# A change to a kernel

A Trainium2 kernel in raw Bass. Each change is traced through the code before it is run; then its result is given, and at the end why.

## The inputs

From the reference program:

~~~python
kernel_name = 'mk_adj_resnorm_d2_adj_r2_12f4eb'
_drawn_inputs = setup_inputs
def setup_inputs(seed: int=0):
    np.random.seed(seed)
    _w = jnp.asarray
    def _rec_inputs():
        import jax
        import jax.numpy as jnp
        _gk = jax.random.key(seed)
        x = -0.0002928 + 1 * jax.random.normal(jax.random.fold_in(_gk, 1), (16, 512, 256), jnp.float32)
        _w = (1.0 + jnp.arange(512, dtype=jnp.float32)) ** (-0.5)
        _w = _w / _w.mean()
        _pij = jnp.clip(0.0078125 * _w[:, None] * _w[None, :], 0.0, 1.0)
        _a = jax.random.uniform(jax.random.fold_in(_gk, 2), (16, 512, 512)) < _pij
        _a = jnp.logical_or(_a, jnp.eye(512, dtype=bool))
        _af = _a.astype(jnp.float32)
        _af = _af * jax.random.uniform(jax.random.fold_in(_gk, 3), (16, 512, 512), jnp.float32, 0.05, 1)
        adj = _af
        return (x, adj)
    x, adj = _rec_inputs()
    def _L0_gnn_setup():
        import jax, jax.numpy as jnp
        import numpy as np
        N = 4096
        F = 256
        C = 256
        key = jax.random.key(seed)
        k1, k2, k3 = jax.random.split(key, 3)
        X = jax.random.normal(k1, (1, N, F), dtype=jnp.float32)
        A = jax.random.uniform(k2, (1, N, N), dtype=jnp.float32)
        kernel = jax.random.normal(k3, (F, C), dtype=jnp.float32) * (1.0 / np.sqrt(F))
        bias = jnp.zeros((C,), dtype=jnp.float32)
        return {'X': X, 'A': A, 'kernel': kernel, 'bias': bias}
    _L0_gnn_all = _L0_gnn_setup()
    _L0_gnn_in = {k: v for k, v in _L0_gnn_all.items() if k in ('kernel', 'bias')}
    del _L0_gnn_all
    def _L1_gnn_setup():
        import jax, jax.numpy as jnp
        import numpy as np
        B, N, DIN, DOUT, K = (4, 1024, 256, 256, 3)
        key = jax.random.key(seed)
        ks = jax.random.split(key, 8)
        X = jax.random.normal(ks[0], (B, N, DIN), dtype=jnp.float32)
        A = jax.random.uniform(ks[1], (B, N, N), dtype=jnp.float32)
        Wv = jax.random.normal(ks[2], (DIN, DOUT), dtype=jnp.float32) * 0.02
        bv = jax.random.normal(ks[3], (DOUT,), dtype=jnp.float32) * 0.02
        aw = jax.random.normal(ks[4], (2 * DOUT, 1), dtype=jnp.float32) * 0.05
        ab = jax.random.normal(ks[5], (1,), dtype=jnp.float32) * 0.05
        Wk = jax.random.normal(ks[6], (K, DIN, DOUT), dtype=jnp.float32) * 0.02
        bk = jax.random.normal(ks[7], (K, DOUT), dtype=jnp.float32) * 0.02
        return {'X': X, 'A': A, 'Wv': Wv, 'bv': bv, 'aw': aw, 'ab': ab, 'Wk': Wk, 'bk': bk}
    _L1_gnn_all = _L1_gnn_setup()
    _L1_gnn_in = {k: v for k, v in _L1_gnn_all.items() if k in ('Wv', 'bv', 'aw', 'ab', 'Wk', 'bk')}
    del _L1_gnn_all
    return {'x': x, 'adj': adj, 'L0_gnn_kernel': _L0_gnn_in['kernel'], 'L0_gnn_bias': _L0_gnn_in['bias'], 'L1_gnn_Wv': _L1_gnn_in['Wv'], 'L1_gnn_bv': _L1_gnn_in['bv'], 'L1_gnn_aw': _L1_gnn_in['aw'], 'L1_gnn_ab': _L1_gnn_in['ab'], 'L1_gnn_Wk': _L1_gnn_in['Wk'], 'L1_gnn_bk': _L1_gnn_in['bk']}
def setup_inputs(seed=0):
    import zlib
    import numpy as np
    out = dict(_drawn_inputs(seed))
    spreads = {'L0_gnn_bias': (0.0, 0.1)}
    factors = {'L1_gnn_Wv': 2.96, 'L1_gnn_bv': 8.0, 'L1_gnn_aw': 3.019}
    for name, (base, spread) in spreads.items():
        noise = np.random.default_rng([zlib.crc32(name.encode()), seed]).standard_normal(out[name].shape)
        drawn = base * np.exp(spread * noise) if base else spread * noise
        out[name] = jnp.asarray(drawn.astype(out[name].dtype))
    for name, factor in factors.items():
        out[name] = (out[name] * factor).astype(out[name].dtype)
    return out
~~~

## The kernel

This version passes the check below. Parts that the changes do not touch are left out, as marked.

~~~python
from contextlib import ExitStack
import concourse.bass as bass
from concourse import mybir
F32 = mybir.dt.float32
F32R = mybir.dt.float32r
ALU = mybir.AluOpType
ACT = mybir.ActivationFunctionType
AX_X = mybir.AxisListType.X
P = 128
SLOPE = 0.2
NORM_EPS = 1e-5
SUM_EPS = 1e-12
def graph_layers(nc, x, adj, adj_t, kern, bias, wv, bv, aw, ab, wk, bk, out):
    G, N, F = x.shape
    NB = N // P
# ... lines 16 to 23 left out
    out_rows = out.rearrange("g (b p) f -> (g b) p f", p=P)
    def graph_of(rows, t):
        return rows[bass.ds(t, NB), :, :].rearrange("b p f -> p b f")
    with ExitStack() as ctx:
        def sb(name, shape, dt=F32):
            return ctx.enter_context(nc.sbuf_tensor(name, shape, dt))
        def sem(name):
            return ctx.enter_context(nc.semaphore(name))
        agg_ps = [ctx.enter_context(nc.psum_tensor(f"agg_ps{f}", [P, N], F32)) for f in range(FB)]
        ring = [ctx.enter_context(nc.psum_tensor(f"ring{i}", [P, 512], F32)) for i in range(NB)]
        turn_ps = [ctx.enter_context(nc.psum_tensor(f"turn_ps{f}", [P, N], F32)) for f in range(FB)]
        target_ps = turn_ps[0]
        def spare_ps(i):
            return agg_ps[i // 2][:, (i % 2) * F:(i % 2 + 1) * F]
        w2s_hi, w2s_lo = sb("w2s_hi", [P, FB, NE], F32R), sb("w2s_lo", [P, FB, NE], F32R)
        w1_hi, w1_lo = sb("w1_hi", [P, FB, F], F32R), sb("w1_lo", [P, FB, F], F32R)
        w0_hi, w0_lo = sb("w0_hi", [P, FB, F], F32R), sb("w0_lo", [P, FB, F], F32R)
        kern_hi, kern_lo = sb("kern_hi", [P, FB, F], F32R), sb("kern_lo", [P, FB, F], F32R)
        bias0 = sb("bias0", [P, F])
        bias1 = sb("bias1", [P, F])
# ... lines 44 to 46 left out
        minus_half = sb("minus_half", [P, NB])
        a_t = [sb(f"a_t{k}", [P, NB, N]) for k in range(2)]
        a_nat = sb("a_nat", [P, NB, N])
        xin = [sb(f"xin{k}", [P, NB, F]) for k in range(2)]
        ah_hi, ah_lo = sb("ah_hi", [P, NB, N], F32R), sb("ah_lo", [P, NB, N], F32R)
        diag = sb("diag", [P, NB, P])
        deg = sb("deg", [P, NB])
        deg1 = sb("deg1", [P, NB])
        dh = [sb(f"dh{k}", [P, NB]) for k in range(2)]
        xd_hi, xd_lo = sb("xd_hi", [P, NB, F], F32R), sb("xd_lo", [P, NB, F], F32R)
        y_hi, y_lo = sb("y_hi", [P, FB, N], F32R), sb("y_lo", [P, FB, N], F32R)
        h0 = sb("h0", [P, NB, F])
        r0 = sb("r0", [P, NB, F])
        x1 = [sb(f"x1_{k}", [P, NB, F]) for k in range(2)]
        x1t_hi, x1t_lo = sb("x1t_hi", [P, FB, N], F32R), sb("x1t_lo", [P, FB, N], F32R)
# ... lines 62 to 64 left out
        u0 = sb("u0", [P, NB, F])
        u1 = sb("u1", [P, NB, F])
        v2_hi, v2_lo = sb("v2_hi", [P, NB, NE], F32R), sb("v2_lo", [P, NB, F], F32R)
        exp_a = sb("exp_a", [P, NB, N])
        exp_b = sb("exp_b", [P, NB, N])
        s_hi, s_lo = sb("s_hi", [P, NB, N], F32R), sb("s_lo", [P, NB, N], F32R)
        row_sum = sb("row_sum", [P, NB])
        row_inv = sb("row_inv", [P, NB])
# ... lines 73 to 79 stand in the diff
        var_eps = [sb(f"var_eps{k}", [P, NB]) for k in range(2)]
        rstd = [sb(f"rstd{k}", [P, NB]) for k in range(2)]
        shift = [sb(f"shift{k}", [P, NB]) for k in range(2)]
        pace = sb("pace", [P, 1])
# ... lines 84 to 89 left out
        bv_rep = exp_b[:, 3, 0:F]
        dots = exp_b[:, 3, F:2 * F]
        bk_rep = h1[:, 0:3, :]
# ... lines 93 to 99 left out
        ld_nat = sem("ld_nat")
        out_free = sem("out_free")
# ... lines 102 to 113 left out
        sv1_done = sem("sv1_done")
# ... lines 115 to 119 left out
        u1_done = sem("u1_done")
        u0_done = sem("u0_done")
        x1_done = sem("x1_done")
        exp_done = sem("exp_done")
# ... lines 124 to 129 stand in the diff
        r0_done = sem("r0_done")
        stat0_done = sem("stat0_done")
        agr0_done = sem("agr0_done")
        eps0_done = sem("eps0_done")
        shift0_done = sem("shift0_done")
# ... lines 135 to 140 left out
        sum_done = sem("sum_done")
        inv_done = sem("inv_done")
        v1_done = sem("v1_done")
        v1_lo_done = sem("v1_lo_done")
        h1_done = sem("h1_done")
        r1_done = sem("r1_done")
        stat1_done = sem("stat1_done")
        agr1_done = sem("agr1_done")
        eps1_done = sem("eps1_done")
        shift1_done = sem("shift1_done")
        deg_done = sem("deg_done")
        deg1_done = sem("deg1_done")
        dh_done = sem("dh_done")
        diag_done = sem("diag_done")
        s_done = sem("s_done")
        low_done = sem("low_done")
        ah_lo_done = sem("ah_lo_done")
        u0_bias_done = sem("u0_bias_done")
        rstd0_done = sem("rstd0_done")
        rstd1_done = sem("rstd1_done")
# ... lines 161 to 164 left out
        def diagonal(tensor, width):
            full = tensor[:, 0, 0:P]
            return bass.AP(full.tensor, full.offset, [list(full.ap[0]), [width + P, NB], [1, P]])
# ... lines 168 to 170 left out
        def _(sp):
            def load_x(t, k):
                sp.dma_start(xin[k][:, :, :], graph_of(x_rows, t)).then_inc(ld_x[k], 16)
            def load_nat(t):
                sp.dma_start(a_nat[:, :, :], graph_of(adj_rows, t)).then_inc(ld_nat, 16)
            def load_at_block(t, k, j):
                sp.dma_start(a_t[k][:, j, :], adj_t_rows[bass.ds(t + j, 1), :, :].rearrange("b p f -> p (b f)"))\
# ... lines 178 to 181 left out
            def store(t):
                sp.wait_ge(out_done, t + 4)
                sp.dma_start(graph_of(out_rows, t), y_out[:, :, :]).then_inc(out_free, 16)
            def ahead(t, k):
                sp.wait_ge(x1_done, t + 4)
                load_x(t + 8, k)
                sp.wait_ge(deg_done, t + 8)
                load_nat(t + 8)
                for j in range(NB):
                    sp.wait_ge(s_done, t + j + 1)
                    load_at_block(t + 8, k, j)
            def load_weights(dst, w, landed):
                sp.dma_start(dst, w.rearrange("(f p) n -> p f n", p=P)).then_inc(landed, 16)
# ... lines 195 to 199 left out
            load_weights(w2s_raw[:, :, 0:F], wk[2], ld_w)
            load_weights(w1_raw, wk[1], ld_w)
            load_weights(w0_raw, wk[0], ld_w)
            sp.wait_ge(deg_done, 4)
# ... lines 204 to 206 left out
            ahead(0, 0)
            with sp.Fori(4, 4 * (G - 4) - 3, 8) as t0:
                for half in range(2):
                    t = t0 + 4 * half
# ... lines 211 to 219 stand in the diff
                for n, (l_hi, l_lo, r_hi, r_lo) in enumerate(terms):
                    pe.matmul(dst[:, 0:r_hi.shape[-1]], l_hi, r_hi, start=(start and n == 0), stop=False)
                    pe.matmul(dst[:, 0:r_lo.shape[-1]], l_hi, r_lo, start=False, stop=False)
                    last = pe.matmul(dst[:, 0:r_hi.shape[-1]], l_lo, r_hi, start=False,
                                     stop=(stop and n == len(terms) - 1))
                return last
            def aggregate(t, between=None, early=False):
                pe.wait_ge(ah_lo_done, t + 4)
                pe.wait_ge(xd_lo_done, t + 4)
                for f in range(FB):
                    if not early:
                        pe.wait_ge(u0_done, t - 8 + FS * (f + 1))
                    cols = slice(f * P, (f + 1) * P)
                    terms = [(xd_hi[:, j, cols], xd_lo[:, j, cols], ah_hi[:, j, :], ah_lo[:, j, :])
                             for j in range(NB)]
                    if f == 0:
                        three_passes(agg_ps[f], terms[:1], stop=False)
                        if between:
                            between()
                        last = three_passes(agg_ps[f], terms[1:], start=False)
                    else:
                        last = three_passes(agg_ps[f], terms)
                    last.then_inc(agg_done, FS)
            def times_kernel(t, first=False):
                pe.wait_ge(y_lo_done, t + 4)
                for i in range(NB):
                    if not first:
                        pe.wait_ge(u1_done, t - 4 + i + 1)
                    rows = slice(i * P, (i + 1) * P)
                    three_passes(ring[i], [(y_hi[:, f, rows], y_lo[:, f, rows], kern_hi[:, f, :], kern_lo[:, f, :])
                                           for f in range(FB)]).then_inc(kern_done, 1)
            def turn_x1(t, k, first=False):
                pe.wait_ge(x1_done, t + 4)
                for f in range(FB):
                    if not first:
                        pe.wait_ge(exp_done if f == 0 else x1t_lo_done, t)
                    for i in range(NB):
                        last = pe.transpose(turn_ps[f][:, i * P:(i + 1) * P], x1[k][:, i, f * P:(f + 1) * P],
                                            ident[:, :])
                    last.then_inc(turn_done, FS)
            def x1_rows(f, i):
                rows = slice(i * P, (i + 1) * P)
                return x1t_hi[:, f, rows], x1t_lo[:, f, rows]
            def times_w2(t, first=False):
                pe.wait_ge(x1t_lo_done, t + 4)
                for i in range(NB):
                    pe.wait_ge(h0_done if first else h1_done, (t + 4 if first else t) - 4 + i + 1)
                    three_passes(ring[i], [(*x1_rows(f, i), w2s_hi[:, f, :], w2s_lo[:, f, :]) for f in range(FB)])\
                        .then_inc(u2_done, 1)
            def times_w1(t):
                for i in range(NB):
                    pe.wait_ge(v2_lo_done, t + i + 1)
                    three_passes(ring[i], [(*x1_rows(f, i), w1_hi[:, f, :], w1_lo[:, f, :]) for f in range(FB)])\
                        .then_inc(uw1_done, 1)
            def times_w0(t, last=False):
                pe.wait_ge(y_lo_done, t + 4 if last else t + 8)
                for i in range(NB):
                    three_passes(spare_ps(i), [(*x1_rows(f, i), w0_hi[:, f, :], w0_lo[:, f, :]) for f in range(FB)])\
                        .then_inc(uw0_done, 1)
            def spread_targets(t):
                pe.wait_ge(score_done, t + 4)
                for i in range(NB):
                    last = pe.transpose(target_ps[:, i * P:(i + 1) * P],
                                        score[:, i, 1:2].to_broadcast([P, P]), ident[:, :])
                last.then_inc(target_done, 4)
            def times_s_v2(t):
                for i in range(NB):
                    pe.wait_ge(h0_done, t + 4 + i + 1)
                    rows = slice(i * P, (i + 1) * P)
                    for j in range(NB):
                        if i == 0:
                            pe.wait_ge(s_lo_done, t + j + 1)
                        done = three_passes(ring[i], [(s_hi[:, j, rows], s_lo[:, j, rows], v2_hi[:, j, :],
                                                       v2_lo[:, j, :])], start=(j == 0), stop=(j == NB - 1))
                    done.then_inc(sv2_done, 1)
            def times_s_v2_by_source(t):
                for j in range(NB):
                    pe.wait_ge(s_lo_done, t + j + 1)
                    for i in range(NB):
                        if j == 0:
                            pe.wait_ge(u1_done, t + i + 1)
                        rows = slice(i * P, (i + 1) * P)
                        done = three_passes(ring[i], [(s_hi[:, j, rows], s_lo[:, j, rows], v2_hi[:, j, :], v2_lo[:, j, :])],
# ... lines 303 to 320 stand in the diff
                if last:
                    times_w0(t, last)
                    times_s_v2_by_source(t)
# ... lines 324 to 339 stand in the diff
                for half in range(2):
                    graph(t0 + 4 * half, 1 - half)
            graph(4 * (G - 1), 1, last=True)
        @block.scalar
        def _(act):
            def high_adj(t, k, first=False):
                act.wait_ge(ld_at[k], loaded_at(k, t))
# ... lines 347 to 355 stand in the diff
                act.wait_ge(ld_x[k], loaded(k, t))
                act.wait_ge(dh_done, t + 4)
                if not first:
                    act.wait_ge(agg_done, t)
                for i in range(NB):
                    act.activation(xd_hi[:, i, :], xin[k][:, i, :], ACT.Copy, scale=dh[k][:, i:i + 1])\
# ... lines 362 to 369 left out
            def high_v2(t):
                for i in range(NB):
                    act.wait_ge(score_done, t + i + 1)
                    act.activation(v2_hi[:, i, 0:F], ring[i][:, 0:F], ACT.Copy).then_inc(v2_hi_done, 1)
            def take_u1(t, i):
                act.wait_ge(uw1_done, t + i + 1)
                act.activation(u1[:, i, :], ring[i][:, 0:F], ACT.Copy).then_inc(u1_done, 1)
# ... lines 377 to 379 left out
            def norm_x1(t, k, i):
                if i == 0:
                    act.wait_ge(shift0_done, t + 4)
                act.activation(x1[k][:, i, :], r0[:, i, :], ACT.Identity, scale=rstd[0][:, i:i + 1],
                               bias=shift[0][:, i:i + 1]).then_inc(x1_done, 1)
            def exps(t, j):
# ... lines 386 to 389 left out
                act.activation(exp_b[:, j, :], target_ps[:, :], ACT.Exp, bias=sj_slope[:, j:j + 1], scale=SLOPE)\
                   .then_inc(exp_done, 1)
            def high_s(t, j):
                act.wait_ge(s_done, t + j + 1)
                act.activation(s_hi[:, j, :], exp_b[:, j, :], ACT.Copy).then_inc(s_hi_done, 1)
# ... lines 395 to 406 stand in the diff
                for j in range(NB - 1):
                    exps(t, j)
                if not last:
                    high_y(t + 4, 0)
# ... lines 411 to 419 stand in the diff
                high_s(t, 3)
                take_u1(t, 3)
                if ahead:
                    row_sums(t + 8)
# ... lines 424 to 426 left out
                if not last:
                    norm_x1(t + 4, 1 - k, 0)
                high_v1(t, 2, 1)
                if not last:
                    norm_x1(t + 4, 1 - k, 1)
                high_v1(t, 3, 1)
                take_u0(t, 0)
                if not last:
                    norm_x1(t + 4, 1 - k, 2)
                take_u0(t, 1)
                if not last:
                    norm_x1(t + 4, 1 - k, 3)
# ... lines 439 to 450 stand in the diff
            high_xd(0, 0, first=True)
            high_y(0, 0)
            row_sums(4)
# ... lines 454 to 461 stand in the diff
                for half in range(2):
                    graph(t0 + 4 * half, 1 - half)
# ... lines 464 to 471 stand in the diff
                for i in range(first_block, first_block + 2):
                    dve.wait_ge(xd_hi_done, t + i + 1)
                    dve.scalar_tensor_tensor(xd_lo[:, i, :], xin[k][:, i, :], dh[k][:, i:i + 1],
                                             xd_hi[:, i, :].bitcast(F32), ALU.mult, ALU.subtract)\
                       .then_inc(xd_lo_done, 1)
            def low_y(t, f):
                dve.wait_ge(y_hi_done, t + FS * (f + 1))
                dve.tensor_tensor(y_lo[:, f, :], agg_ps[f][:, :], y_hi[:, f, :].bitcast(F32), ALU.subtract)\
                   .then_inc(y_lo_done, FS)
            def layer0_out(t, k, i):
                dve.wait_ge(kern_done, t + i + 1)
                dve.scalar_tensor_tensor(h0[:, i, :], ring[i][:, 0:F], dh[k][:, i:i + 1], bias0[:, :],
                                         ALU.mult, ALU.add).then_inc(h0_done, 1)
            def residual0(t, k, i):
                dve.wait_ge(h0_done, t + i + 1)
                dve.scalar_tensor_tensor(r0[:, i, :], h0[:, i, :], 0.0, xin[k][:, i, :],
                                         ALU.max, ALU.add).then_inc(r0_done, 1)
# ... lines 489 to 503 stand in the diff
                    dve.tensor_tensor(x1t_lo[:, f, :], turn_ps[f][:, :], x1t_hi[:, f, :].bitcast(F32), ALU.subtract)\
                       .then_inc(x1t_lo_done, FS)
            def take_v2(t):
                for s in range(NB + 1):
                    if s == NB:
                        source_scores(t)
                    if s < NB:
                        dve.wait_ge(u2_done, t + s + 1)
                        dve.tensor_copy(score[:, s, :], ring[s][:, S_J:S_I + 1]).then_inc(score_done, 1)
                    if s >= 1:
                        i = s - 1
                        dve.wait_ge(v2_hi_done, t + i + 1)
                        dve.tensor_tensor(v2_lo[:, i, :], ring[i][:, 0:F], v2_hi[:, i, 0:F].bitcast(F32),
                                          ALU.subtract).then_inc(v2_lo_done, 1)
            def source_scores(t):
                dve.wait_ge(score_done, t + 4)
                dve.tensor_scalar(sj[:, :], score[:, :, 0], score_bias[:, 0:1], None, ALU.add).then_inc(sj_done, 2)
                dve.tensor_scalar(sj_slope[:, :], score[:, :, 0], score_bias[:, 0:1], SLOPE, ALU.add, ALU.mult)\
# ... lines 522 to 525 left out
            def low_s(t, j):
                dve.wait_ge(s_hi_done, t + j + 1)
                dve.tensor_tensor(s_lo[:, j, :], exp_b[:, j, :], s_hi[:, j, :].bitcast(F32), ALU.subtract)\
                   .then_inc(s_lo_done, 1)
            def sum_rows(t, i):
# ... lines 531 to 539 stand in the diff
                                         ALU.mult, ALU.add).then_inc(v1_done, 1)
            def low_v1(t, i, n):
                dve.wait_ge(v1_hi_done, t + i + n)
                dve.tensor_tensor(v1_lo[:, i:i + n, :], v1[:, i:i + n, :], v1_hi[:, i:i + n, :].bitcast(F32),
                                  ALU.subtract).then_inc(v1_lo_done, n)
            def make_h1(t, i):
                dve.wait_ge(sv1_done, t + i + 1)
# ... lines 547 to 579 stand in the diff
                larger_exp(t, 3)
# ... lines 581 to 590 stand in the diff
                    layer0_out(t + 4, 1 - k, 0)
                low_s(t, 3)
                if not last:
# ... lines 594 to 601 left out
                    sum_rows(t, 0)
                    residual0(t + 4, 1 - k, 3)
                    invert_rows(t, 0)
                    layer0_stats(t + 4, 2)
                    make_v1(t, 0)
                    layer0_stats(t + 4, 3)
                    sum_rows(t, 1)
                    moments(t + 4, 0, stat0_done, agr0_done)
# ... lines 610 to 654 stand in the diff
            dve.tensor_copy(ah_hi[:, :, :], a_t[0][:, :, :]).then_inc(ah_hi_done, 4)
# ... lines 656 to 663 stand in the diff
            dve.wait_ge(diag_done, 4)
            dve.tensor_tensor(diagonal(ah_lo, N), diag[:, :, :], diagonal(ah_hi, N).bitcast(F32), ALU.subtract)\
               .then_inc(ah_lo_done, 4)
# ... lines 667 to 671 left out
            dve.tensor_tensor(kern_lo[:, :, :], kern_raw, kern_hi[:, :, :].bitcast(F32), ALU.subtract)\
# ... lines 673 to 675 left out
            done = 1
            for c in range(2):
                for f in range(FB):
                    dve.tensor_tensor_reduce(dots, wv_raw[:, f, :], aw_rep[:, c, :], 1.0, 0.0, ALU.mult, ALU.add,
                                             w2s_raw[:, f, F + c:F + c + 1]).then_inc(set_dve, 1)
                    done += 1
                    dve.wait_ge(set_dve, done)
                dve.tensor_tensor_reduce(dots, bv_rep, aw_rep[:, c, :], 1.0, 0.0, ALU.mult, ALU.add,
                                         bv_dot[:, c:c + 1]).then_inc(set_dve, 1)
                done += 1
                dve.wait_ge(set_dve, done)
            dve.scalar_tensor_tensor(score_bias[:, :], bv_dot[:, 0:1], ab_rep[:, :], bv_dot[:, 1:2],
                                     ALU.add, ALU.add)
            low_y(0, 0)
            dve.tensor_tensor(bias1[:, :], bk_rep[:, 0, :], bk_rep[:, 1, :], ALU.add)
# ... lines 691 to 693 left out
            done += 1
            low_y(0, 1)
            for s in range(NB + 2):
                if s < NB:
                    layer0_out(0, 0, s)
                if 1 <= s <= NB:
                    residual0(0, 0, s - 1)
                if s >= 2:
# ... lines 702 to 710 stand in the diff
                split = dve.tensor_tensor(lo[:, :, :], raw, hi[:, :, :].bitcast(F32), ALU.subtract)
            split.then_inc(weights_ready, 1)
            low_x1t(0)
            dve.wait_ge(weights_ready, 1)
            graph(0, 0, first=True)
            with dve.Fori(4, 4 * (G - 4) - 3, 8) as t0:
                for half in range(2):
                    graph(t0 + 4 * half, 1 - half)
# ... lines 719 to 727 stand in the diff
                if j == 0:
                    pool.wait_ge(ld_at[k], loaded_at(k, t))
                pool.wait_ge(max_done, t + j + 1)
                pool.tensor_tensor(exp_b[:, j, :], a_t[k][:, j, :], exp_a[:, j, :], ALU.mult).then_inc(s_done, 1)
            def degrees(t, k):
                pool.wait_ge(deg_done, t + 4)
                pool.tensor_tensor(deg1[:, :], deg[:, :], ones4[:, :], ALU.add).then_inc(deg1_done, 4)
                pool.wait_ge(deg1_done, t + 4)
                pool.tensor_tensor(dh[k][:, :], deg1[:, :], minus_half[:, :], ALU.pow).then_inc(dh_done, 4)
            def add_identity(t, k):
                pool.wait_ge(ld_at[k], loaded_at(k, t))
                pool.wait_ge(ah_lo_done, t)
                pool.tensor_tensor(diag[:, :, :], diagonal(a_t[k], N), on_diagonal, ALU.add).then_inc(diag_done, 2)
            def high_diagonal(t, k):
                pool.wait_ge(ah_hi_done, t + 4)
                pool.tensor_tensor(diagonal(ah_hi, N), diagonal(a_t[k], N), on_diagonal, ALU.add)\
                    .then_inc(diag_done, 2)
            def low_adj(t, k, j):
                if j == 0:
# ... lines 747 to 763 stand in the diff
                if not first:
                    root(t - 4, 1, eps1_done, rstd1_done)
                if ahead:
                    degrees(t + 8, k)
# ... lines 768 to 779 stand in the diff
            pool.wait_ge(const_ready, 3)
            pool.affine_select(out=ident[:, :], in_=ident[:, :], compare_op=ALU.not_equal, fill=1.0, base=0,
                               pattern=[[-1, P]], channel_multiplier=1).then_inc(const_ready, 1)
            pool.wait_ge(const_ready, 4)
            pool.memset(y_out[:, 0, 0:1], 0.0).then_inc(out_free, 16)
# ... lines 785 to 787 left out
            high_diagonal(4, 1)
            low_adj(4, 1, 0)
            low_adj(4, 1, 1)
# ... lines 791 to 796 stand in the diff
                for half in range(2):
                    graph(t0 + 4 * half, 1 - half)
# ... lines 799 to 805 stand in the diff
    import numpy as _np
    import concourse.bacc as _bacc
    from concourse import mybir as _mybir
# ... lines 809 to 823 left out
~~~

## The check

Each version is built for the chip and then run in the instruction-level simulator with its race detector on. The run must end, and the outputs must be finite and agree with the reference within bounds. A version can fail by a data race, a semaphore race, a deadlock, NaN or inf, wrong values, a read of memory that it has not written, or a refusal by the build. The simulator fills memory that was never written with NaN and refuses most reads of bytes that still belong to an earlier tile. The race detector takes semaphore waits and drains, with what follows from them, as order. Queue order serves between TensorE's matmuls and transposes, except in the row-tile case below; on another engine it does not order a compute instruction's write after an earlier compute instruction's read, whatever the distance. It also counts as data races, when nothing orders them, two engines on one PSUM bank and 32-partition quadrant, reads included; two matmuls from different row tiles of one tiling mode into one bank and quadrant; and two Pool instructions in which different Q7 cores both read or both write the same 16 partitions, the cores being counted from each operand's start partition. A wait on an engine's compute instruction covers its earlier compute instructions. Most reads of SBUF or PSUM bytes last written under another tensor's name are refused, padding included.

## Change 1, to the kernel above

~~~diff
--- before.py
+++ after.py
@@ -73,7 +73,7 @@
         v1 = sb("v1", [P, NB, F])
         v1_hi, v1_lo = sb("v1_hi", [P, NB, F], F32R), sb("v1_lo", [P, NB, F], F32R)
         h1 = sb("h1", [P, NB, F])
-        r1 = sb("r1", [P, NB, F])
+        r1 = [sb(f"r1_{k}", [P, NB, F]) for k in range(2)]
         y_out = sb("y_out", [P, NB, F])
         stats = [sb(f"stats{k}", [P, NB, 6]) for k in range(2)]
         mean_var = [sb(f"mean_var{k}", [P, NB, 2]) for k in range(2)]
@@ -124,6 +124,7 @@
         s_hi_done = sem("s_hi_done")
         v1_hi_done = sem("v1_hi_done")
         out_done = sem("out_done")
+        last_out_done = sem("last_out_done")
         xd_lo_done = sem("xd_lo_done")
         y_lo_done = sem("y_lo_done")
         h0_done = sem("h0_done")
@@ -211,9 +212,14 @@
                     ahead(t, 1 - half)
                     store(t - 4)
             ahead(4 * (G - 3), 1)
-            for g in range(G - 4, G):
+            for g in range(G - 4, G - 1):
                 store(4 * g)
-            sp.wait_ge(out_free, 16 * (G + 1))
+            for half in range(2):
+                blocks = slice(2 * half, 2 * half + 2)
+                sp.wait_ge(out_done, 4 * (G - 1) + half + 1)
+                sp.wait_ge(last_out_done, half + 1)
+                sp.dma_start(graph_of(out_rows, 4 * (G - 1))[:, blocks, :], y_out[:, blocks, :]).then_inc(out_free, 16)
+            sp.wait_ge(out_free, 16 * (G + 2))
         @block.tensor
         def _(pe):
             def three_passes(dst, terms, start=True, stop=True):
@@ -303,18 +309,20 @@
                                             start=(j == 0), stop=(j == NB - 1))
                         if j == NB - 1:
                             done.then_inc(sv2_done, 1)
-            def times_s_v1(t, i, last=False):
-                if i == 0:
-                    pe.wait_ge(v1_lo_done, t + 4)
+            def times_s_v1(t, i, sources=range(NB)):
+                pe.wait_ge(v1_lo_done, t + 4 if NB - 1 in sources else t + 1)
+                pe.wait_ge(v1_done, t + i + 1)
                 rows = slice(i * P, (i + 1) * P)
-                three_passes(ring[i], [(s_hi[:, j, rows], s_lo[:, j, rows], v1_hi[:, j, :], v1_lo[:, j, :])
-                                       for j in range(NB)]).then_inc(sv1_done, 1)
+                done = three_passes(ring[i], [(s_hi[:, j, rows], s_lo[:, j, rows], v1_hi[:, j, :], v1_lo[:, j, :])
+                                              for j in sources], start=0 in sources, stop=NB - 1 in sources)
+                if NB - 1 in sources:
+                    done.then_inc(sv1_done, 1)
             def graph(t, k, first=False, last=False):
                 times_w2(t, first)
-                if first or last:
+                if last:
                     spread_targets(t)
                 else:
-                    aggregate(t + 4, between=lambda: spread_targets(t))
+                    aggregate(t + 4, between=lambda: spread_targets(t), early=first)
                 times_w1(t)
                 if not last:
                     times_kernel(t + 4)
@@ -324,16 +332,18 @@
                 else:
                     times_s_v2(t)
                     times_w0(t)
-                for i in range(NB):
-                    times_s_v1(t, i, last)
+                if last:
+                    for i in range(NB):
+                        times_s_v1(t, i, sources=[0])
+                for i in range(NB):
+                    times_s_v1(t, i, range(1 if last else 0, NB))
                     if i == 1 and not last:
                         turn_x1(t + 4, 1 - k)
             pe.wait_ge(const_ready, 4)
             aggregate(0, early=True)
             pe.wait_ge(kernel_ready, 1)
             times_kernel(0, first=True)
-            pe.wait_ge(y_lo_done, 4)
-            aggregate(4, between=lambda: turn_x1(0, 0, first=True), early=True)
+            turn_x1(0, 0, first=True)
             pe.wait_ge(weights_ready, 1)
             graph(0, 0, first=True)
             with pe.Fori(4, 4 * (G - 2) - 3, 8) as t0:
@@ -347,9 +357,9 @@
                 if not first:
                     act.wait_ge(agg_done, t)
                 act.activation(ah_hi[:, :, :], a_t[k][:, :, :], ACT.Copy).then_inc(ah_hi_done, 4)
-            def row_sums(t):
+            def row_sums(t, blocks=NB):
                 act.wait_ge(ld_nat, t * 4 + 16)
-                for i in range(NB):
+                for i in range(blocks):
                     act.activation(a_nat[:, i, :], a_nat[:, i, :], ACT.Copy, accum_out=deg[:, i:i + 1])\
                        .then_inc(deg_done, 1)
             def high_xd(t, k, first=False):
@@ -395,12 +405,12 @@
             def high_v1(t, i, n):
                 act.wait_ge(v1_done, t + i + n)
                 act.activation(v1_hi[:, i:i + n, :], v1[:, i:i + n, :], ACT.Copy).then_inc(v1_hi_done, n)
-            def norm_out(t, first_block):
+            def norm_out(t, k, first_block, n=2):
+                act.wait_ge(shift1_done, t + (first_block + 2 if n == 1 else 4))
                 if first_block == 0:
-                    act.wait_ge(shift1_done, t + 4)
                     act.wait_ge(out_free, t * 4 + 16)
-                for i in range(first_block, first_block + 2):
-                    act.activation(y_out[:, i, :], r1[:, i, :], ACT.Identity, scale=rstd[1][:, i:i + 1],
+                for i in range(first_block, first_block + n):
+                    act.activation(y_out[:, i, :], r1[k][:, i, :], ACT.Identity, scale=rstd[1][:, i:i + 1],
                                    bias=shift[1][:, i:i + 1]).then_inc(out_done, 1)
             def graph(t, k, first=False, last=False, ahead=True):
                 high_v2(t)
@@ -411,9 +421,9 @@
                 exps(t, NB - 1)
                 if not last:
                     high_y(t + 4, 1)
+                take_u1(t, 0)
                 high_s(t, 0)
                 high_s(t, 1)
-                take_u1(t, 0)
                 take_u1(t, 1)
                 high_s(t, 2)
                 take_u1(t, 2)
@@ -439,12 +449,12 @@
                 take_u0(t, 2)
                 take_u0(t, 3)
                 if not first:
-                    norm_out(t - 4, 0)
+                    norm_out(t - 4, 1 - k, 0)
                 if not last:
                     high_x1t(t + 4)
                 if not first:
-                    norm_out(t - 4, 2)
-            row_sums(0)
+                    norm_out(t - 4, 1 - k, 2)
+            row_sums(0, blocks=2)
             for dst, src in ((aw_rep[:, 0, :], aw[0:F, 0]), (aw_rep[:, 1, :], aw[F:2 * F, 0]), (bv_rep, bv),
                              (bk_rep, bk), (bias0[:, :], bias), (ab_rep[:, :], ab)):
                 act.dma_start(dst, src.partition_broadcast(P)).then_inc(ld_rep, 16)
@@ -454,8 +464,8 @@
             high_y(0, 1)
             high_adj(4, 1)
             high_xd(4, 1)
-            for i in range(NB):
-                norm_x1(0, 0, i)
+            norm_x1(0, 0, 0)
+            norm_x1(0, 0, 1)
             high_x1t(0)
             graph(0, 0, first=True)
             with act.Fori(4, 4 * (G - 4) - 3, 8) as t0:
@@ -464,8 +474,8 @@
             graph(4 * (G - 3), 1)
             graph(4 * (G - 2), 0, ahead=False)
             graph(4 * (G - 1), 1, last=True, ahead=False)
-            norm_out(4 * (G - 1), 0)
-            norm_out(4 * (G - 1), 2)
+            norm_out(4 * (G - 1), 1, 0, n=1)
+            norm_out(4 * (G - 1), 1, 2, n=1)
         @block.vector
         def _(dve):
             def low_xd(t, k, first_block):
@@ -489,15 +499,15 @@
             def layer0_stats(t, i):
                 dve.wait_ge(r0_done, t + i + 1)
                 dve.bn_stats(stats[0][:, i, :], r0[:, i, :]).then_inc(stat0_done, 1)
-            def moments(t, layer, stat_done, agr_done):
-                dve.wait_ge(stat_done, t + 4)
+            def moments(t, layer, stat_done, agr_done, i0=0, n=NB):
+                dve.wait_ge(stat_done, t + i0 + n)
                 dve.memset(pace[:, :], 0.0)
-                for i in range(NB):
+                for i in range(i0, i0 + n):
                     dve.bn_aggr(mean_var[layer][:, i, :], stats[layer][:, i, :]).then_inc(agr_done, 1)
-            def add_eps(t, layer, agr_done, eps_done):
-                dve.wait_ge(agr_done, t + 4)
-                dve.tensor_scalar(var_eps[layer][:, :], mean_var[layer][:, :, 1], NORM_EPS, None, ALU.add)\
-                   .then_inc(eps_done, 4)
+            def add_eps(t, layer, agr_done, eps_done, i0=0, n=NB):
+                dve.wait_ge(agr_done, t + i0 + n)
+                dve.tensor_scalar(var_eps[layer][:, i0:i0 + n], mean_var[layer][:, i0:i0 + n, 1], NORM_EPS, None,
+                                  ALU.add).then_inc(eps_done, n)
             def low_x1t(t):
                 for f in range(FB):
                     dve.wait_ge(x1t_hi_done, t + FS * (f + 1))
@@ -531,9 +541,9 @@
                 dve.wait_ge(sv2_done, t + i + 1)
                 dve.tensor_scalar(row_sum[:, i:i + 1], ring[i][:, F:F + 1], SUM_EPS, None, ALU.add)\
                    .then_inc(sum_done, 1)
-            def invert_rows(t, i):
-                dve.wait_ge(sum_done, t + i + 1)
-                dve.reciprocal(row_inv[:, i:i + 1], row_sum[:, i:i + 1]).then_inc(inv_done, 1)
+            def invert_rows(t, i, n=1):
+                dve.wait_ge(sum_done, t + i + n)
+                dve.reciprocal(row_inv[:, i:i + n], row_sum[:, i:i + n]).then_inc(inv_done, n)
             def make_v1(t, i):
                 dve.wait_ge(inv_done, t + i + 1)
                 dve.scalar_tensor_tensor(v1[:, i, :], ring[i][:, 0:F], row_inv[:, i:i + 1], u1[:, i, :],
@@ -547,33 +557,36 @@
                 dve.wait_ge(u0_bias_done, t + i + 1)
                 dve.scalar_tensor_tensor(h1[:, i, :], ring[i][:, 0:F], row_inv[:, i:i + 1], u0[:, i, :],
                                          ALU.mult, ALU.add).then_inc(h1_done, 1)
-            def layer1_out(t, k):
-                dve.wait_ge(h1_done, t + 4)
-                dve.scalar_tensor_tensor(r1[:, :, :], h1[:, :, :], 0.0, x1[k][:, :, :], ALU.max, ALU.add)\
-                   .then_inc(r1_done, 4)
-            def layer1_out_block(t, k, i):
-                dve.wait_ge(h1_done, t + i + 1)
-                dve.scalar_tensor_tensor(r1[:, i, :], h1[:, i, :], 0.0, x1[k][:, i, :], ALU.max, ALU.add)\
-                   .then_inc(r1_done, 1)
-            def layer1_stats(t, i, n=2):
-                if i == 0 or n == 1:
-                    dve.wait_ge(r1_done, t + 4 if n == 2 else t + i + 1)
-                for m in range(i, i + n):
-                    dve.bn_stats(stats[1][:, m, :], r1[:, m, :]).then_inc(stat1_done, 1)
-            def shift_by(t, layer, rstd_done, shift_done):
-                dve.wait_ge(rstd_done, t + 4)
-                dve.scalar_tensor_tensor(shift[layer][:, :], mean_var[layer][:, :, 0], -1.0, rstd[layer][:, :],
-                                         ALU.mult, ALU.mult).then_inc(shift_done, 4)
+            def layer1_out(t, k, i, n=1):
+                dve.wait_ge(h1_done, t + i + n)
+                dve.scalar_tensor_tensor(r1[k][:, i:i + n, :], h1[:, i:i + n, :], 0.0, x1[k][:, i:i + n, :],
+                                         ALU.max, ALU.add).then_inc(r1_done, n)
+            def layer1_stats(t, k, i):
+                dve.wait_ge(r1_done, t + i + 1)
+                dve.bn_stats(stats[1][:, i, :], r1[k][:, i, :]).then_inc(stat1_done, 1)
+            def shift_by(t, layer, rstd_done, shift_done, i0=0, n=NB):
+                dve.wait_ge(rstd_done, t + i0 + n)
+                dve.scalar_tensor_tensor(shift[layer][:, i0:i0 + n], mean_var[layer][:, i0:i0 + n, 0], -1.0,
+                                         rstd[layer][:, i0:i0 + n], ALU.mult, ALU.mult).then_inc(shift_done, n)
+            def norm_block(dst, src, layer, i):
+                return dve.tensor_scalar(dst[:, i, :], src[:, i, :], rstd[layer][:, i:i + 1],
+                                         shift[layer][:, i:i + 1], ALU.mult, ALU.add)
+            def low_adj(t, k, j):
+                dve.wait_ge(diag_done, t + 4)
+                dve.tensor_tensor(ah_lo[:, j, :], a_t[k][:, j, :], ah_hi[:, j, :].bitcast(F32), ALU.subtract)\
+                   .then_inc(low_done, 1)
             def graph(t, k, first=False, last=False, ahead=True):
                 take_v2(t)
                 if not first:
-                    layer1_out(t - 4, 1 - k)
+                    layer1_out(t - 4, 1 - k, 2, n=2)
+                    layer1_stats(t - 4, 1 - k, 1)
                 larger_exp(t, 0)
                 if not first:
-                    layer1_stats(t - 4, 0)
+                    layer1_stats(t - 4, 1 - k, 2)
+                    layer1_stats(t - 4, 1 - k, 3)
                 larger_exp(t, 1)
                 if not first:
-                    layer1_stats(t - 4, 2)
+                    moments(t - 4, 1, stat1_done, agr1_done)
                 larger_exp(t, 2)
                 if not last:
                     low_y(t + 4, 0)
@@ -581,10 +594,8 @@
                 if not last:
                     low_y(t + 4, 1)
                 if not first:
-                    moments(t - 4, 1, stat1_done, agr1_done)
+                    add_eps(t - 4, 1, agr1_done, eps1_done)
                 low_s(t, 0)
-                if not first:
-                    add_eps(t - 4, 1, agr1_done, eps1_done)
                 low_s(t, 1)
                 low_s(t, 2)
                 if not last:
@@ -610,45 +621,53 @@
                     invert_rows(t, 1)
                     add_eps(t + 4, 0, agr0_done, eps0_done)
                     make_v1(t, 1)
+                    sum_rows(t, 2)
+                    invert_rows(t, 2)
+                    make_v1(t, 2)
+                    shift_by(t + 4, 0, rstd0_done, shift0_done)
+                    sum_rows(t, 3)
+                    invert_rows(t, 3)
+                    make_v1(t, 3)
+                    low_v1(t, 2, 1)
+                    low_v1(t, 3, 1)
                 else:
-                    for i in range(2):
+                    for i in range(NB):
                         sum_rows(t, i)
-                        invert_rows(t, i)
-                        make_v1(t, i)
-                sum_rows(t, 2)
-                invert_rows(t, 2)
-                make_v1(t, 2)
-                if not last:
-                    shift_by(t + 4, 0, rstd0_done, shift0_done)
-                low_v1(t, 0, 2)
-                sum_rows(t, 3)
-                invert_rows(t, 3)
-                make_v1(t, 3)
-                low_v1(t, 2, 1)
-                low_v1(t, 3, 1)
+                    invert_rows(t, 0, n=NB)
+                    make_v1(t, 0)
+                    make_v1(t, 1)
+                    low_v1(t, 0, 1)
+                    make_v1(t, 2)
+                    make_v1(t, 3)
+                    low_v1(t, 1, 1)
+                    low_v1(t, 2, 2)
                 if not first:
                     shift_by(t - 4, 1, rstd1_done, shift1_done)
                 if ahead:
                     low_xd(t + 8, k, 0)
                     low_xd(t + 8, k, 2)
-                make_h1(t, 0)
-                make_h1(t, 1)
                 if last:
-                    dve.wait_ge(out_done, t)
-                    layer1_out_block(t, k, 0)
-                    layer1_stats(t, 0, 1)
-                    layer1_out_block(t, k, 1)
+                    for s in range(NB + 2):
+                        if s >= 2:
+                            layer1_stats(t, k, s - 2)
+                        if s < NB:
+                            make_h1(t, s)
+                        if 1 <= s <= NB:
+                            layer1_out(t, k, s - 1)
+                        if s in (3, 5):
+                            moments(t, 1, stat1_done, agr1_done, s - 3, 2)
+                            add_eps(t, 1, agr1_done, eps1_done, s - 3, 2)
                 else:
+                    make_h1(t, 0)
+                    if ahead:
+                        low_adj(t + 8, k, NB - 1)
+                    make_h1(t, 1)
+                    layer1_out(t, k, 0)
+                    layer1_stats(t, k, 0)
                     low_x1t(t + 4)
-                make_h1(t, 2)
-                if last:
-                    layer1_stats(t, 1, 1)
-                    layer1_out_block(t, k, 2)
-                    layer1_stats(t, 2, 1)
-                make_h1(t, 3)
-                if last:
-                    layer1_out_block(t, k, 3)
-                    layer1_stats(t, 3, 1)
+                    make_h1(t, 2)
+                    layer1_out(t, k, 1)
+                    make_h1(t, 3)
             dve.memset(v2_hi[:, :, F:F + 1].bitcast(F32), 1.0)
             dve.memset(v2_hi[:, :, F + 1:F + 2].bitcast(F32), 0.0)
             dve.wait_ge(ld_at[0], loaded_at(0, 0))
@@ -656,8 +675,12 @@
             dve.wait_ge(const_ready, 4)
             dve.tensor_tensor(diag[:, :, :], diagonal(a_t[0], N), on_diagonal, ALU.add).then_inc(diag_done, 2)
             dve.wait_ge(ah_hi_done, 4)
-            dve.tensor_tensor(ah_lo[:, :, :], a_t[0][:, :, :], ah_hi[:, :, :].bitcast(F32), ALU.subtract)\
-               .then_inc(low_done, 4)
+            for half in (slice(0, 2), slice(2, 4)):
+                dve.tensor_tensor(ah_lo[:, half, :], a_t[0][:, half, :], ah_hi[:, half, :].bitcast(F32),
+                                  ALU.subtract).then_inc(low_done, 2)
+                if half.start == 0:
+                    dve.wait_ge(ld_nat, 16)
+                    dve.tensor_reduce(deg[:, 2:4], a_nat[:, 2:4, :], AX_X, ALU.add).then_inc(deg_done, 2)
             dve.wait_ge(diag_done, 2)
             dve.wait_ge(low_done, 4)
             dve.tensor_copy(diagonal(ah_hi, N), diag[:, :, :]).then_inc(diag_done, 2)
@@ -702,9 +725,12 @@
                     layer0_stats(0, s - 2)
             moments(0, 0, stat0_done, agr0_done)
             add_eps(0, 0, agr0_done, eps0_done)
+            shift_by(0, 0, rstd0_done, shift0_done)
+            dve.wait_ge(shift0_done, 4)
+            norm_block(x1[0], r0, 0, 2).then_inc(x1_done, 1)
+            norm_block(x1[0], r0, 0, 3).then_inc(x1_done, 1)
             low_xd(4, 1, 0)
             low_xd(4, 1, 2)
-            shift_by(0, 0, rstd0_done, shift0_done)
             dve.wait_ge(set_dve, done)
             dve.tensor_tensor(bias1[:, :], bias1[:, :], bk_rep[:, 2, :], ALU.add)
             for lo, raw, hi in ((w2s_lo, w2s_raw, w2s_hi), (w1_lo, w1_raw, w1_hi), (w0_lo, w0_raw, w0_hi)):
@@ -719,9 +745,11 @@
             graph(4 * (G - 3), 1)
             graph(4 * (G - 2), 0, ahead=False)
             graph(4 * (G - 1), 1, last=True, ahead=False)
-            moments(4 * (G - 1), 1, stat1_done, agr1_done)
-            add_eps(4 * (G - 1), 1, agr1_done, eps1_done)
-            shift_by(4 * (G - 1), 1, rstd1_done, shift1_done)
+            for i in (0, 2):
+                shift_by(4 * (G - 1), 1, rstd1_done, shift1_done, i, 2)
+                dve.wait_ge(out_free, 4 * 4 * (G - 1) + 16)
+                dve.wait_ge(shift1_done, 4 * (G - 1) + i + 2)
+                norm_block(y_out, r1[1], 1, i + 1).then_inc(last_out_done, 1)
         @block.gpsimd
         def _(pool):
             def make_s(t, k, j):
@@ -747,17 +775,21 @@
                     pool.wait_ge(diag_done, t + 4)
                 pool.tensor_tensor(ah_lo[:, j, :], a_t[k][:, j, :], ah_hi[:, j, :].bitcast(F32), ALU.subtract)\
                     .then_inc(low_done, 1)
-                if j == NB - 1:
-                    pool.wait_ge(low_done, t + 4)
-                    pool.tensor_tensor(diagonal(ah_lo, N), diag[:, :, :], diagonal(ah_hi, N).bitcast(F32),
-                                       ALU.subtract).then_inc(ah_lo_done, 4)
+            def low_diagonal(t):
+                pool.wait_ge(low_done, t + 4)
+                pool.tensor_tensor(diagonal(ah_lo, N), diag[:, :, :], diagonal(ah_hi, N).bitcast(F32),
+                                   ALU.subtract).then_inc(ah_lo_done, 4)
             def add_bias(t, i):
                 pool.wait_ge(u0_done, t + i + 1)
                 pool.tensor_tensor(u0[:, i, :], u0[:, i, :], bias1[:, :], ALU.add).then_inc(u0_bias_done, 1)
-            def root(t, layer, eps_done, rstd_done):
-                pool.wait_ge(eps_done, t + 4)
-                pool.tensor_tensor(rstd[layer][:, :], var_eps[layer][:, :], minus_half[:, :], ALU.pow)\
-                    .then_inc(rstd_done, 4)
+            def root(t, layer, eps_done, rstd_done, i=0, n=NB):
+                pool.wait_ge(eps_done, t + i + n)
+                pool.tensor_tensor(rstd[layer][:, i:i + n], var_eps[layer][:, i:i + n], minus_half[:, 0:n], ALU.pow)\
+                    .then_inc(rstd_done, n)
+            def low_v1(t, i, n):
+                pool.wait_ge(v1_hi_done, t + i + n)
+                pool.tensor_tensor(v1_lo[:, i:i + n, :], v1[:, i:i + n, :], v1_hi[:, i:i + n, :].bitcast(F32),
+                                   ALU.subtract).then_inc(v1_lo_done, n)
             def graph(t, k, first=False, last=False, ahead=True):
                 for j in range(NB):
                     make_s(t, k, j)
@@ -768,12 +800,15 @@
                     add_identity(t + 8, k)
                 if not last:
                     root(t + 4, 0, eps0_done, rstd0_done)
+                    low_v1(t, 0, 2)
                 if ahead:
                     high_diagonal(t + 8, k)
                 for i in range(NB):
                     add_bias(t, i)
-                    if ahead:
+                    if ahead and i < NB - 1:
                         low_adj(t + 8, k, i)
+                if ahead:
+                    low_diagonal(t + 8)
             pool.memset(ident[:, :], 0.0).then_inc(const_ready, 1)
             pool.memset(ones4[:, :], 1.0).then_inc(const_ready, 1)
             pool.memset(minus_half[:, :], -0.5).then_inc(const_ready, 1)
@@ -791,6 +826,7 @@
             root(0, 0, eps0_done, rstd0_done)
             low_adj(4, 1, 2)
             low_adj(4, 1, 3)
+            low_diagonal(4)
             pool.wait_ge(weights_ready, 1)
             graph(0, 0, first=True)
             with pool.Fori(4, 4 * (G - 4) - 3, 8) as t0:
@@ -799,7 +835,8 @@
             graph(4 * (G - 3), 1)
             graph(4 * (G - 2), 0, ahead=False)
             graph(4 * (G - 1), 1, last=True, ahead=False)
-            root(4 * (G - 1), 1, eps1_done, rstd1_done)
+            root(4 * (G - 1), 1, eps1_done, rstd1_done, 0, 2)
+            root(4 * (G - 1), 1, eps1_done, rstd1_done, 2, 2)
 _NAMES = ['x', 'adj', 'L0_gnn_kernel', 'L0_gnn_bias', 'L1_gnn_Wv', 'L1_gnn_bv', 'L1_gnn_aw', 'L1_gnn_ab',
           'L1_gnn_Wk', 'L1_gnn_bk']
 def kernel(**inputs):
~~~

### Trace

1. The hunks in order.
- `r1` becomes two buffers `r1[k]`.
- New semaphore `last_out_done`.
- SP: the last store is split into two halves; the final wait becomes `16 * (G + 2)`.
- PE `times_s_v1` takes `sources`. In the last graph it runs source 0 first, then 1..3. `aggregate(4)` moves into graph 0, and one `y_lo_done` wait goes.
- ACT: `row_sums(0, blocks=2)`, `norm_out` with `k` and `n`, `take_u1(t, 0)` earlier, and two `norm_x1` in the prologue instead of four.
- DVE: `moments`, `add_eps`, `shift_by` and `invert_rows` take ranges. Layer 1 output and statistics are spread over two graphs. `low_adj` block 3 is taken over, the last graph is rewritten and `dve.wait_ge(out_done, t)` removed. The prologue reduces `deg[:, 2:4]` and normalises x1 blocks 2 and 3. The tail has `shift_by` halves and `norm_block`.
- Pool: `low_diagonal` split off, `low_v1(t, 0, 2)` added, `root` takes ranges, and two half roots form the tail.

2. `r1[k]`: graph t writes blocks 0 and 1 of `r1[k]`. Graph t+4 writes blocks 2 and 3 through `layer1_out(t - 4, 1 - k, 2, n=2)`, the same buffer. ACT reads it at the end of graph t+4, and the next write is late in graph t+8. There DVE has waited on `v2_hi_done` of graph t+8, an ACT increment after that read. Growth is 4 KiB per partition; the total cannot be formed from the printed lines.

3. Store counts: the memset gives 16, stores g=0..14 give 240, the halves give 32, so 288 = 16*18. DVE and ACT wait for 4*60+16 = 256 before writing `y_out`, which is the memset plus 15 stores. The half stores need `out_done` 61, and ACT raises that only after its own 256. No later increment can stand in for an earlier one.

4. PE, last graph (t=60): the first pass waits `v1_lo_done` 61 and `v1_done` 60+i+1. Can 61 be met without the previous graph's Pool part? PE waited for 60 in graph 56, before any `sv2_done` of graph 60, so no. `v1_done` covers the DVE reads of `ring[i]`. Each ring has its own bank, starts once at source 0 and continues with `start=False`. This closes.

5. Aggregate move: `times_kernel(0)` waits `y_lo_done` 4, so the dropped wait is redundant. `aggregate(4)` in graph 0 needs `ah_lo_done` 8 and `xd_lo_done` 8, from `low_diagonal(4)` and `low_xd(4, 1, ...)`, both before their graph 0. From PE, ACT's `high_adj(4)` and `high_xd(4)` need only `agg_done` 4. No cycle is visible.

6. Prologue `deg`: ACT gives 2 and DVE gives 2. ACT cannot go on to the increments of `row_sums(4)` until `ld_nat` 32, which SP starts only after `deg_done` 4. Both shares are therefore in. `a_nat[:, 2:4, :]` is read by DVE and blocks 0 and 1 are written by ACT, disjoint. `x1_done` 4 likewise needs ACT's 2 and DVE's 2, since `norm_x1(4, ...)` comes only in graph 0. The builder's argument order for `tensor_reduce` cannot be told from the printed lines.

7. `low_adj` on DVE for block 3: it waits `diag_done` t+12, raised by `high_diagonal(t + 8)` after `ah_hi_done`, which follows ACT's `agg_done` t+8 wait. PE's reads of the old `ah_lo` are finished. The later reload of `a_t[k]` block 3 waits `s_done`, behind `max_done` from a later DVE instruction. `low_diagonal` waits the full `low_done` count. Ordered.

8. `low_v1` on Pool: it needs `v1_hi_done` t+2, from ACT after DVE's `make_v1` 0 and 1. `root` before it serves DVE's `shift_by(t + 4, 0, ...)`. No circle is visible. The operands are in SBUF and v1_lo's previous PE readers precede `sv2_done`.

9. `stats[1]` and `mean_var[1]`, ordinary graphs: `layer1_stats(t, k, 0)` overwrites a slot that `bn_aggr` of t-4 read, and `add_eps` waited `agr1_done` between. `bn_aggr` of t-4 overwrites what `shift_by` of t-8 read. ACT's `norm_out` waited `shift1_done` for it and DVE's `take_v2(t)` waits a later ACT increment. This holds.

10. The last graph without `dve.wait_ge(out_done, t)`: does `moments(60, 1, ..., 0, 2)` write `mean_var[1]` while `shift_by(56, 1, ...)` still reads it? `layer1_out` waits `h1_done` 61, an increment by a DVE instruction after that `shift_by`, and such a wait covers earlier ones. Closed for `mean_var[1]`.

11. What of `rstd[1]` and `shift[1]`, which belong to ACT's readers too? ACT in graph 60 ends with `take_u0(t, 3)`, `norm_out(t - 4, 1 - k, 0)`, `norm_out(t - 4, 1 - k, 2)`. Those four activations read `rstd[1][:, i:i + 1]` and `shift[1][:, i:i + 1]` of graph 56 and raise `out_done` to 60.

12. The new writer is Pool's tail `root(60, 1, ..., 0, 2)`, writing `rstd[1][:, 0:2]` after `eps1_done` 62. DVE raises 62 at s=3. Its sources by then are: `sv1_done` up to 64 from PE; `u0_bias_done` 64 from Pool, in turn `u0_done` 64 from ACT's `take_u0(t, 3)`; and DVE's own `h1_done`, `r1_done`, `stat1_done`, `agr1_done`. The latest ACT instruction in this chain is `take_u0(t, 3)`, which stands before `norm_out(56, ...)`. PE's chain has `v1_lo_done` and `v1_done`, and these reach only ACT's `high_v1`, earlier still. Pool's own last graph waits nothing from `norm_out`.

13. So nothing orders Pool's write of `rstd[1][:, 0:2]` after ACT's reads of the same bytes. The removed wait for `out_done` 60 stood ahead of the layer 1 chain to `eps1_done` and did close this. The wait `dve.wait_ge(out_free, 256)` does imply `out_done` 60 through store g=14, but it comes after `shift_by(..., 0, 2)` and after both `add_eps`, so it cannot hold back either root. The second root, columns 2 and 3, is equally unordered.

14. DVE's tail `shift_by(60, 1, ..., 0, 2)` waits only `rstd1_done` 62 and writes `shift[1][:, 0:2]`, which ACT's `norm_out(56, ...)` reads as bias. This has the same gap. For i=2 the `out_free` wait of the first trip has passed, so that shift write is ordered.

15. Remaining: `r1[1]` in the last graph was last read by `norm_out(52, ...)` at the end of graph 56, before ACT's graph 60 increments that DVE has waited for. The tail `norm_out(..., n=1)` waits 62 and 64, and DVE's blocks 1 and 3 are disjoint from ACT's 0 and 2. Sound.

16. Weighing: no certain build fault, deadlock or count fault appears. The missing order in steps 12 to 14 holds on every schedule as an absent edge, since between two engines the detector takes only waits and drains, with what follows from them, as order. Timing may still leave the values right, but the forecast is a reported data race on `rstd[1]` or `shift[1]` between ACT's `norm_out` of graph 56 and the last graph's layer 1 root or shift.

Verdict before the run: it fails with a data race (chance of passing: 8 in 100).

### Result

The version failed with a data race.

~~~text
RaceCondition: Single-core race (core 0)
WRITE(rstd1) without proper synchronization with prior op READ(rstd1) which is Activation instruction #762, but this WRITE is only synchronized with Activation instructions through #761.
Prior Instruction I-1879 : ACT Activation wait:S[out_free]>=240 out=[dt.float32@y_out_set:[[1024, 128], [1, 256]]] in=[dt.float32@r1_0_set:[[1024, 128], [1, 256]], dt.float32@shift1_set:[[4, 128], [1, 1]], dt.float32@rstd1_set:[[4, 128], [1, 1]], 0] func=ActivationFunctionType.Identity  update:S[out_done]++1
Current Instruction I-3164 :  PL TensorTensor out=[dt.float32@rstd1_set:[[4, 128], [1, 2]]] in=[dt.float32@var_eps1_set:[[4, 128], [1, 2]], dt.float32@minus_half_set:[[4, 128], [1, 2]]] op=AluOpType.pow  update:S[rstd1_done]+=2
~~~

## Trying a fix

Steps 12 and 13 found this: Pool I-3164 writes `rstd1` columns 0 and 1 ordered only through Activation #761, while `norm_out(56, ...)`, I-1879 (#762), still reads. One Pool wait for `out_done` 60 orders both roots and, through `rstd1_done`, step 14's `shift[1]` writes.

~~~diff
--- before.py
+++ after.py
@@ -836,4 +836,5 @@
             graph(4 * (G - 2), 0, ahead=False)
             graph(4 * (G - 1), 1, last=True, ahead=False)
+            pool.wait_ge(out_done, 4 * (G - 1))
             root(4 * (G - 1), 1, eps1_done, rstd1_done, 0, 2)
             root(4 * (G - 1), 1, eps1_done, rstd1_done, 2, 2)
~~~

Count 60 covers all four `norm_out(56, ...)` reads, and DVE's tail shifts wait for the roots. ACT reaches 60 from `shift1_done` 60 and `out_free` 240, neither needing Pool's tail, so no circle forms. Increment 61 needs `shift1_done` 62, after this wait, so no semaphore race follows. No space is added. The remaining risk is a second fault hidden behind the first, perhaps in a left-out line. Chance of passing: 86 in 100.

The patched version passed the check.

The run confirms that the wait closes the reported race without a deadlock or semaphore race in the simulator; the patched version was not run on a chip. It cures the fault and undoes no part of the change. The first root, on columns 0 and 1, needs only `out_done` 58, so waiting for 60 orders it after two reads more than it must; the second root needs the full 60. Restoring `dve.wait_ge(out_done, t)` would also mend it, but would hold back DVE's last layer 1 chain.

## Why change 1 failed

The rule that decides the case, from the check's text, is that only waits and drains, with what follows from them, order a write after another engine's read. Before the change, `dve.wait_ge(out_done, t)` with t = 60 stood ahead of the last layer 1 chain and protected these lines. The Trainium skill's architecture overview says engines run in parallel and unsynchronised access to the same memory is a real hazard, so a chip could normalise graph 56 with graph 60's values (not run).

The trace in hindsight. The forecast was right. Steps 11 to 13 decided it: step 12 named the last ACT instruction that the remaining waits reach, and step 13 named the removed wait. These steps hold.

The counts of step 3 hold when recounted: 16 + 240 + 32 = 288 = 16*18, and 4*60 + 16 = 256.

The second race in step 14, on `shift[1]`, is not in the message. The patched version does not have it, because `shift_by` waits `rstd1_done` after Pool's new wait.

Step 6 rested partly on left-out SP lines and left the `tensor_reduce` argument order open. The patched version, otherwise identical, passes, which settles this doubt for the simulator, and likewise the counts and the absence of a deadlock.

To carry over. When a wait is dropped from a chain, list every later access, on the waiting engine and on others, that the wait ordered directly or by transitivity. Here these include Pool's writes of the single-buffered `rstd[1]` and DVE's own writes of `shift[1]`. Then find the last instruction of the awaited engine that the remaining waits actually reach, and compare it with the last one that touches the same bytes.
